# A change to a kernel

A Trainium2 kernel in raw Bass. Each change is traced through the code before it is run; then its result is given, and at the end why.

## The inputs

The reference program's inputs, by name, type and shape:

~~~text
x: float32 [16, 112, 256]
ctx_1024: float32 [16, 375, 256]
fside_BxSxS2_0: float32 [16, 112, 375]
mask_BxSxS2_ik1: int32 [16, 112, 375]
g_xattn: float32 [1]
g_ffn: float32 [1]
L0_xattn_wq_k: float32 [256, 256]
L0_xattn_wq_b: float32 [256]
L0_xattn_wk_k: float32 [256, 256]
L0_xattn_wk_b: float32 [256]
L0_xattn_wv_k: float32 [256, 256]
L0_xattn_wv_b: float32 [256]
L0_xattn_wo_k: float32 [256, 256]
L0_xattn_wo_b: float32 [256]
L0_ffn_norm_weight: float32 [256]
L0_ffn_router_w: float32 [8, 256]
L0_ffn_sw1: float32 [256, 1024]
L0_ffn_sb1: float32 [1024]
L0_ffn_sw2: float32 [1024, 256]
L0_ffn_sb2: float32 [256]
L0_ffn_ew1: float32 [8, 256, 1024]
L0_ffn_eb1: float32 [8, 1024]
L0_ffn_ew2: float32 [8, 1024, 256]
L0_ffn_eb2: float32 [8, 256]
~~~

## The kernel

This version passes the check below. Parts that the changes do not touch are left out, as marked.

~~~python
from contextlib import ExitStack
import concourse.bass as bass
from concourse import mybir
F32, F16, I32 = mybir.dt.float32, mybir.dt.float16, mybir.dt.int32
ALU = mybir.AluOpType
ACT = mybir.ActivationFunctionType
AX = mybir.AxisListType
P = 128
B, S, D = 16, 112, 256
S2, H = 375, 16
DH = D // H
T = B * S
NT = T // P
NTP = 8
KC = 3
KP = S2 // KC
ND = D // P
E, F = 8, 1024
NF = F // P
TILE = 256
ST = T // TILE
RT = (2 * T + E * (TILE - 1)) // TILE
ZT = -(-(RT + 2) // (B - 2))
ROWS = ZT * (B - 2) * TILE
assert ROWS >= (RT + 2) * TILE
RW = 2 * D + 4
YPAD = 4
YROWS = YPAD + 2 * T
SMALLS = 9
PROBS = 8
PREP = 4
BIAS_TILES = 2
LEAD = 3
ZEROS = B - 2
QB = 4
QC = B // QB
Q_TILES = [range(-(-c * QB * S // P), -(-(c + 1) * QB * S // P)) for c in range(QC)]
W_ORDER = (1, 0, 2, 3)
HI, LO = 0, 1
PASSES = ((HI, HI), (HI, LO), (LO, HI))
ORDER = [h + d for h in range(0, H, 4) for d in (0, 2, 1, 3)]
SLOT = 64
STACK = 3 * DH
Q_PARTS, K_PARTS = (HI, LO, HI), (HI, HI, LO)
BACK = 2
LN_EPS, RMS_EPS = 1e-5, 1e-8
BIG = 3.0e38
def flamingo_block(nc, x, ctx, gp, mask, g_xattn, g_ffn, wq, bq, wk, bk, wv, bv, wo, bo, nw, router,
# ... lines 49 to 51 left out
    k_scratch = nc.dram_tensor("k_scratch", (B, H, STACK, S2), F16, kind="Internal").ap()
    q_scratch = nc.dram_tensor("q_scratch", (H, STACK, T), F16, kind="Internal").ap()
    x_sent = nc.dram_tensor("x_sent", (ROWS, RW), F16, kind="Internal").ap()
    y_back = nc.dram_tensor("y_back", (YROWS, D), F32, kind="Internal").ap()
    with ExitStack() as st:
        def sb(name, shape, dt):
            return st.enter_context(nc.sbuf_tensor(name, shape, dt))
        def sem(name):
            return st.enter_context(nc.semaphore(name))
# ... lines 61 to 118 left out
        before = sb("before", [P, 2, NTP + NT, E], F32)
# ... lines 120 to 134 left out
        PAD = 2 * DH
# ... lines 136 to 138 left out
        NX = 2 * ND * F // 2 // D
        y_sb = sb("y_sb", [P, TILE // P, D], F32)
        zero = y_sb[:, :, :].rearrange("p a d -> p (a d)").bitcast(F16)
        ps = st.enter_context(nc.psum_tensor("ps", [P, 8, 512], F32))
        SC, PT, OB, PR = (0, 1), (2, 3), (4, 5), (6, 7)
# ... lines 144 to 185 left out
        SC_FREE, PROBS_FREE, PT_FREE, AT_FREE, O_FREE, Y_FREE = 2, PROBS, 2, 2, 2, 1
        def bank(n, rows, cols):
            return ps[0:rows, n, 0:cols]
        POOL_HEADS = (0, 4, 8, 12)
        NPOOL, NDVE = len(POOL_HEADS), H - len(POOL_HEADS)
        def by_pool(n):
            return sum(m <= n for m in POOL_HEADS)
        def by_dve(n):
            return n + 1 - by_pool(n)
        def turned_ctx(k):
            return ps[:, PR[k], 0:KC * P].bitcast(F16).rearrange("p (a c n) -> p a c n", a=2, c=KC)
        def turned_sums(p):
            return ps[:, OB[p], 256:256 + ND * S].rearrange("p (c q) -> p c q", c=ND)
# ... lines 199 to 202 left out
            def load_x(n):
                rows = slice(n * half * P, (n + 1) * half * P)
                sp.dma_start(x_sb[:, n * half:(n + 1) * half], x_rows[rows].rearrange("(i p) d -> p i d", p=P)).then_inc(in_x[n], 16)
            def load_attention_weights(n):
                sp.dma_start(wstage[:, n], w_of[n].rearrange("(c p) n -> p c n", p=P)).then_inc(in_w[n], 16)
            def load_context(b, p):
                sp.dma_start(ctx_in[:, p], ctx[bass.ds(b, 1)].rearrange("a (c p) d -> p (a c) d", p=KP)).then_inc(in_ctx[p], 16)
            def load_mask(b, p):
                sp.dma_start(mask_in[:, p], mask[bass.ds(b, 1)].rearrange("a q k -> q (a k)")).then_inc(in_mask[p], 16)
            def load_group_prob(b, p):
                sp.dma_start(gp_in[:, p], gp[bass.ds(b, 1)].rearrange("a q k -> q (a k)")).then_inc(in_gp[p], 16)
# ... lines 214 to 251 left out
            def load_weights(e):
                if e > 0:
                    sp.wait_ge(w1_lo, e + 1)
                sp.dma_start(w1s[:, :, :], ew1[e].rearrange("(c p) f -> p c f", p=P)).then_inc(in_w1, 16)
                if e > 0:
                    sp.wait_ge(w2_lo, e + 1)
                sp.dma_start(w2s[:, :, :], ew2[e].rearrange("(c p) d -> p c d", p=P)).then_inc(in_w2, 16)
            restack_keys(0, 0)
            sp.wait_ge(gap_zero, 1)
            def restack_queries(c):
                cols = slice(c * QB * S, (c + 1) * QB * S)
                sp.wait_ge(q_hi, ND * (c + 1))
                sp.wait_ge(q_lo, ND * (c + 1))
                for m in range(ND):
                    for n, a in enumerate(Q_PARTS):
                        sp.dma_start(q_scratch[m * H // ND:(m + 1) * H // ND, n * DH:(n + 1) * DH, cols], qT[:, a, m, cols]).then_inc(q_out, 16)
                sp.wait_ge(q_out, 96 * (c + 1))
                for par in range(2):
                    sp.dma_start(q_stack[par * SLOT:par * SLOT + STACK, :, cols],
                                 q_scratch[:, :, cols].rearrange("(j e) r t -> e r j t", e=2)[par]).then_inc(q_in[c], 16)
            restack_queries(0)
            sp.wait_ge(sent_zero, 1)
            def send_zeros(t):
                sp.dma_start(x_sent[bass.ds(t * ZT * TILE, ZT * TILE)].rearrange("(a p) c -> p a c", p=P),
                             zero[:, 0:RW].unsqueeze(1).to_broadcast([P, ZT * TILE // P, RW])).then_inc(z_done, 16)
            def next_sides(t, p):
                next_t = sp.compute_val(t + 1)
                sp.wait_ge(in_x[0], 16)
                sp.wait_ge(ctx_lo, next_t)
                sp.wait_ge(neg_made, next_t)
                load_context(t + 2, p)
                load_mask(t + 2, p)
            def step(t, p, more=True):
                if not (isinstance(t, int) and t == 0):
                    turned, used = sp.compute_val(7 * t), sp.compute_val(NPOOL * t)
                    sp.wait_ge(in_x[0], 16)
                    sp.wait_ge(prep_mm, turned)
                    sp.wait_ge(gp_times, used)
                    load_group_prob(t + 1, 1 - p)
                restack_keys(t + 1, 1 - p)
                if more:
                    next_sides(t + 1, 1 - p)
                if isinstance(t, int) and t + 1 < QC:
                    restack_queries(t + 1)
                if isinstance(t, int) and t + 1 == QC:
                    sp.wait_ge(small_T, 2)
                    sp.dma_start(w1s[:, :, :], sw1.rearrange("(c p) f -> p c f", p=P)).then_inc(in_w1, 16)
                    sp.wait_ge(w_lo, 4)
                    sp.dma_start(w2s[:, :, :], sw2.rearrange("(c p) d -> p c d", p=P)).then_inc(in_w2, 16)
                if more:
                    send_zeros(t)
# ... lines 303 to 336 left out
        def _(pool):
# ... lines 338 to 347 left out
            def make_neg(b, p, n):
                loaded = pool.compute_val(16 * n)
                pool.wait_ge(consts, 4)
                pool.wait_ge(in_mask[p], loaded)
                pool.tensor_scalar(neg[:, p], mask_in[:, p], 1.0e9, -1.0e9, ALU.mult, ALU.add).then_inc(neg_made, 1)
            def take_queries(b, p, part):
                rows, pairs = slice(0, SLOT + STACK), slice(part * H // 4, (part + 1) * H // 4)
                pool.tensor_copy(qb[rows, p, pairs], q_stack[rows, pairs, bass.ds(b * S, S)]).then_inc(qb_made, 1)
            def context_high(b, p, n, turned, chunks):
                loaded = pool.compute_val(16 * n)
                pool.wait_ge(consts, 4)
                pool.wait_ge(in_ctx[p], loaded)
                if turned is not None:
                    pool.wait_ge(prep_mm, turned)
                pool.tensor_copy(ctx_pair[:, HI, chunks], ctx_in[:, p, chunks]).then_inc(ctx_hi, chunks.stop - chunks.start)
            def context_low(b, p):
                now = pool.compute_val(KC * b + KC)
                pool.wait_ge(consts, 4)
                pool.wait_ge(ctx_hi, now)
                pool.tensor_tensor(ctx_pair[:, LO], ctx_in[:, p], ctx_pair[:, HI], ALU.subtract).then_inc(ctx_lo, 1)
# ... lines 368 to 389 left out
            def times_group_prob(t, n, p, loaded=None):
                now = pool.compute_val(H * t + n + 1)
                pool.wait_ge(consts, 4)
                if loaded is not None:
                    loaded = pool.compute_val(16 * loaded)
                    pool.wait_ge(in_gp[p], loaded)
                pool.wait_ge(exp_made, now)
                pool.tensor_tensor(probs[:, n % PROBS], probs[:, n % PROBS], gp_in[:, p], ALU.mult).then_inc(gp_times, 1)
            def step(t, p, own, ahead, more=True, last=False):
                for k, n in enumerate(POOL_HEADS):
                    times_group_prob(t, n, p, own if k == 0 else None)
                    if k == 0 and more:
                        turned = pool.compute_val(7 * t + 9)
                        context_high(t + 2, p, own + 1, turned, slice(0, 2))
                    if k == 1 and more:
                        context_high(t + 2, p, own + 1, turned, slice(2, KC))
                    if k == 1 and not last:
                        done = pool.compute_val(H * t + SC_FREE)
                        pool.wait_ge(consts, 4)
                        pool.wait_ge(sc_read, done)
                        make_neg(t + 1, 1 - p, ahead)
                    if k == 2 and more:
                        context_low(t + 2, p)
                    if not more:
                        first = (k + (len(POOL_HEADS) if last else 0)) * BIAS_TILES
                        if first < NT:
                            tiles = slice(first, min(first + BIAS_TILES, NT))
                            pool.tensor_tensor(x_sb[:, tiles], x_sb[:, tiles],
                                               bo_bc[:, :].unsqueeze(1).to_broadcast([P, tiles.stop - first, D]), ALU.add).then_inc(resid, 1)
                    if k in (2, 3) and not last:
                        take_queries(t + 1, 1 - p, k - 2)
# ... lines 421 to 434 left out
            def split_low(n, p):
                pool.wait_ge(w1_hi, n + 1)
                pool.tensor_tensor(w1[:, p, LO], w1s[:, :, :], w1[:, p, HI], ALU.subtract).then_inc(w1_lo, 1)
                pool.wait_ge(w2_hi, n + 1)
                pool.tensor_tensor(w2[:, p, LO], w2s[:, :, :], w2[:, p, HI], ALU.subtract).then_inc(w2_lo, 1)
# ... lines 440 to 451 left out
            for e in range(E):
                first = pool.value_load(tile_of[0:1, e:e + 1], min_val=e, max_val=RT)
                end = pool.value_load(tile_of[0:1, e + 1:e + 2], min_val=e + 1, max_val=RT)
                if e + 1 < E:
                    split_low(e + 2, e % 2)
                with pool.Fori(first, end) as r:
                    made, gone = pool.compute_val(2 * r + 2 * ST + 4), pool.compute_val(32 * r + 32)
                    pool.wait_ge(consts, 4)
                    pool.wait_ge(y_made, made)
                    for a in range(TILE // P):
                        pool.indirect_dma_start(y_back[:, :], bass.IndirectOffsetOnAxis(ap=dest[:, a:a + 1], axis=0),
                                                y_sb[:, a], None).then_inc(y_out, 16)
                    pool.wait_ge(consts, 4)
                    pool.wait_ge(y_out, gone)
                    pool.sem_inc(y_free, 1)
        @block.scalar
        def _(act):
            def weights_high(n):
                act.wait_ge(in_w[n], 16)
                act.activation(wpair[:, n, HI], wstage[:, n], ACT.Copy, scale=0.25 if n == 0 else 1.0).then_inc(w_hi, 1)
            def turned_high(tiles):
                for i in tiles:
                    act.wait_ge(xn_T, i + 1)
                    act.activation(xnT[:, HI, :, i * P:(i + 1) * P], bank(i % 4, P, D).rearrange("p (c t) -> p c t", c=ND),
                                   ACT.Copy).then_inc(xn_hi, 1)
            def queries_high(c):
                for m in range(ND):
                    act.wait_ge(q_mm, ND * c + m + 1)
                    act.activation(qT[:, HI, m, c * QB * S:(c + 1) * QB * S], bank(OB[m], P, QB * S), ACT.Identity,
                                   bias=bcol[:, m:m + 1]).then_inc(q_hi, 1)
            def prep_piece(b, k, p):
                act.wait_ge(prep_mm, 7 * b + k + 1)
                if k < 2:
                    act.activation(ctxT[:, :, k].rearrange("p a (c n) -> p a c n", c=KC), turned_ctx(k)[:, :, :, 0:KP],
                                   ACT.Copy).then_inc(prep_act, 1)
                elif k < 4:
                    if not (isinstance(b, int) and b == 0):
                        act.wait_ge(k_out, 96 * b)
                    act.activation(kT[:, HI, k - 2], bank(PR[k - 2], P, S2), ACT.Identity,
                                   bias=bcol[:, k:k + 1]).then_inc(prep_act, 1)
                elif k == 6:
                    act.activation(gpT[:, p], bank(PR[1], KP, KC * S).rearrange("p (c q) -> p c q", c=KC), ACT.Copy).then_inc(prep_act, 1)
                elif k == 4:
                    if isinstance(b, int) and b == 0:
                        act.wait_ge(pad_zero, 2)
                    act.activation(head_columns(p, 0, 2), bank(PR[1], KP, 2 * D).rearrange("p (c h d) -> p c h d", c=2, h=H),
                                   ACT.Copy).then_inc(prep_act, 1)
                else:
                    act.activation(head_columns(p, 2, 3), bank(PR[0], KP, D).rearrange("p (c h d) -> p c h d", c=1, h=H),
                                   ACT.Copy).then_inc(prep_act, 1)
            def head_columns(p, first, end):
                return values_pad[p][:, first:end, 0:H * PAD].rearrange("p c (h e) -> p c h e", h=H)[:, :, :, DH:PAD]
            def take_sums(t, p):
                act.wait_ge(rT_mm, t + 1)
                act.wait_ge(o_read, t + O_FREE)
                act.activation(rT[:, :, :], turned_sums(p), ACT.Copy).then_inc(rT_made, 1)
            def split_out(t):
                act.wait_ge(o_read, t + 1 + O_FREE)
                act.activation(oT[:, HI, :, bass.ds(t * S, S)], o32[:, :, :], ACT.Copy).then_inc(oT_hi, 1)
            weights_high(W_ORDER[0])
            act.wait_ge(small_T, 1)
            act.activation(bcol[:, 0:2], bank(PR[0], P, 4)[:, 0:2], ACT.Copy, scale=0.25).then_inc(small_out, 1)
            act.activation(bcol[:, 2:4], bank(PR[0], P, 4)[:, 2:4], ACT.Copy).then_inc(small_out, 1)
            weights_high(W_ORDER[1])
            act.wait_ge(dve_ask, 1)
            act.activation(nrm[:, 1], nrm[:, 0], ACT.Sqrt).then_inc(act_gave, 1)
            for k in range(4):
                prep_piece(0, k, 0)
            turned_high(Q_TILES[0])
            turned_high(Q_TILES[1])
            queries_high(0)
            weights_high(W_ORDER[2])
            weights_high(W_ORDER[3])
            act.wait_ge(in_small, 16 * SMALLS)
            act.activation(bv_pair[:, HI], bv_in[:, :], ACT.Copy).then_inc(w_hi, 1)
            for c in range(1, QC):
                if c + 1 < QC:
                    turned_high(Q_TILES[c + 1])
                queries_high(c)
            for k in range(4, 7):
                prep_piece(0, k, 0)
            act.wait_ge(small_T, 3)
            act.activation(b1[:, :, :], bank(PT[0], P, NF * (E + 1)).rearrange("p (f e) -> p f e", f=NF), ACT.Copy).then_inc(small_out, 1)
            act.activation(routerT[:, HI], bank(PT[1], P, ND * E).rearrange("p (c e) -> p c e", c=ND), ACT.Copy).then_inc(small_out, 1)
            act.activation(gates[:, :], gates[:, :], ACT.Tanh).then_inc(act_gave, 1)
            def copy_probs(t, n):
                act.wait_ge(pt_made, 16 * t + n + 1 + PROBS_FREE)
                act.wait_ge(av_made, 8 * t + n // 2 - 1 + AT_FREE)
                act.activation(probsT[:, n % 4], bank(PT[n % 2], KP, KC * S).rearrange("p (c q) -> p c q", c=KC), ACT.Copy).then_inc(pt_copied, 1)
            pieces = {0: 1, 3: 2, 5: 3, 11: 4, 13: 5, 14: 6}
            def step(t, p, first=False, t_next=True, t_after=True):
                act.wait_ge(rr_made, t + 1)
                for n in range(H):
                    act.wait_ge(sc_read, 16 * t + n + 1 + SC_FREE)
                    act.activation(probs[:, n % PROBS], probs[:, n % PROBS], ACT.Exp, bias=negmax[:, p, n:n + 1], scale=-1.0,
                                   accum_out=rowsum[:, p, ORDER[n]:ORDER[n] + 1]).then_inc(exp_made, 1)
                    if n - LEAD + 1 in POOL_HEADS:
                        copy_probs(t, n - LEAD + 1)
                    if t_next and n in pieces:
                        prep_piece(t + 1, pieces[n], 1 - p)
                    if t_after and n == H - 1:
                        prep_piece(t + 2, 0, p)
                    if n == 6 and not first:
                        take_sums(t - 1, 1 - p)
                    if n == 10 and not first:
                        split_out(t - 1)
            prep_piece(1, 0, 1)
            step(0, 0, first=True)
            with act.Fori(0, B // 2 - 2) as i:
                step(2 * i + 1, 1)
                step(2 * i + 2, 0)
            step(B - 3, 1)
            step(B - 2, 0, t_after=False)
            step(B - 1, 1, t_next=False, t_after=False)
            take_sums(B - 1, 1)
            split_out(B - 1)
            act.wait_ge(in_w1, 16)
            act.activation(w1[:, 0, HI], w1s[:, :, :], ACT.Copy).then_inc(w1_hi, 1)
            act.wait_ge(in_w2, 16)
            act.activation(w2[:, 0, HI], w2s[:, :, :], ACT.Copy).then_inc(w2_hi, 1)
            act.wait_ge(dve_ask, 2)
            act.activation(nrm[:, 1], nrm[:, 0], ACT.Sqrt).then_inc(act_gave, 1)
            def turned(i):
                act.wait_ge(n2_T, i + 1)
                act.activation(x2T[:, :, :, i * P:(i + 1) * P].rearrange("p a c t -> p (a c) t"),
                               ps[:, i % 4, 0:D].bitcast(F16).rearrange("p (c t) -> p c t", t=P), ACT.Copy).then_inc(n2_Ts, 1)
            act.wait_ge(root_made, 1)
            for i in range(NT):
                act.wait_ge(n2_made, i + 1)
                act.activation(xpair[:, i, 0:D], xn2[:, i], ACT.Copy, scale=nrm[:, 2, i:i + 1]).then_inc(n2_hi, 1)
                if i >= 2:
                    turned(i - 2)
            turned(NT - 2)
            turned(NT - 1)
            def split_high(n, p):
                act.wait_ge(in_w1, 16 * n + 16)
                act.activation(w1[:, p, HI], w1s[:, :, :], ACT.Copy).then_inc(w1_hi, 1)
            def activate(i, e):
                for f in range(NF):
                    act.wait_ge(h_mm, NF * i + (f | 1) + 1)
                    act.activation(hid32[:, f], ps[:, f // 2 % 4, f % 2 * TILE:(f % 2 + 1) * TILE], ACT.Relu,
                                   bias=b1[:, f, e:e + 1]).then_inc(h_relu, 1)
            def take_tile(r):
                act.wait_ge(xT_mm, r + 1)
                act.activation(xT[:, :, :], ps[:, 6, 0:2 * TILE].bitcast(F16).rearrange("p (c t) -> p c t", c=2 * ND),
                               ACT.Copy).then_inc(xT_made, 1)
            def load_tile(r):
                act.dma_start(xin[:, :, :], x_sent[bass.ds(r * TILE, TILE)].rearrange("(a p) c -> p a c", p=P)).then_inc(x_in, 16)
            activate(0, E)
            split_high(1, 1)
            with act.Fori(1, ST) as i:
                activate(i, E)
            act.wait_ge(dve_ask, 3)
            act.activation(top[:, 6:8], top[:, 6:8], ACT.Exp, scale=-1.0).then_inc(act_gave, 1)
            take_tile(0)
            act.wait_ge(words_taken, 1)
            load_tile(1)
            act.wait_ge(tiles_made, 1)
            for e in range(E):
                first = act.value_load(tile_of[0:1, e:e + 1], min_val=e, max_val=RT)
                end = act.value_load(tile_of[0:1, e + 1:e + 2], min_val=e + 1, max_val=RT)
                if e + 1 < E:
                    split_high(e + 2, e % 2)
                with act.Fori(first, end) as r:
                    activate(r + ST, e)
                    take_tile(r + 1)
                    taken = act.compute_val(r + 2)
                    act.wait_ge(consts, 3)
                    act.wait_ge(words_taken, taken)
                    load_tile(r + 2)
            loaded = act.compute_val(end * 16 + 32)
            act.wait_ge(consts, 3)
            act.wait_ge(x_in, loaded)
        @block.tensor
        def _(pe):
            pe.wait_ge(consts, 3)
            pe.wait_ge(in_bias, 32)
            pe.transpose(bank(PR[0], P, 4), bcol_in[:, :], ident[0:4, 0:4]).then_inc(small_T, 1)
            def turn_x(tiles):
                for i in tiles:
                    pe.wait_ge(xn_made, i + 1)
                    if i >= 4:
                        pe.wait_ge(xn_lo, i - 3)
                    for c in range(ND):
                        mm = pe.transpose(ps[:, i % 4, c * P:(c + 1) * P], xn[:, i % NX, c * P:(c + 1) * P], ident[:, :])
                    mm.then_inc(xn_T, 1)
            def queries(c):
                pe.wait_ge(w_lo, 2)
                pe.wait_ge(xn_hi, Q_TILES[c].stop)
                pe.wait_ge(xn_lo, Q_TILES[c].stop)
                for m in range(ND):
                    if c > 0:
                        pe.wait_ge(q_lo, ND * (c - 1) + m + 1)
                    parts = [(w, a, k) for k in range(ND) for w, a in PASSES]
                    for j, (w, a, k) in enumerate(parts):
                        mm = pe.matmul(bank(OB[m], P, QB * S), wpair[:, 0, w, k, m * P:(m + 1) * P],
                                       xnT[:, a, k, c * QB * S:(c + 1) * QB * S], start=(j == 0), stop=(j == len(parts) - 1))
                    mm.then_inc(q_mm, 1)
            def turn_ctx(b, k):
                if k == 0:
                    pe.wait_ge(ctx_lo, b + 1)
                    if isinstance(b, int) and b == 0:
                        pe.wait_ge(small_out, 2)
                    else:
                        pe.wait_ge(prep_act, 7 * b - 1)
                elif not (isinstance(b, int) and b == 0):
                    pe.wait_ge(prep_act, 7 * b)
                for a in range(2):
                    for c in range(KC):
                        mm = pe.transpose(turned_ctx(k)[:, a, c, 0:KP], ctx_pair[:, a, c, k * P:(k + 1) * P], ident16[0:KP, 0:KP])
                mm.then_inc(prep_mm, 1)
            def keys(b, m, part):
                if part == 0:
                    pe.wait_ge(prep_act, 7 * b + 2)
                    if isinstance(b, int) and b == 0 and m == 0:
                        pe.wait_ge(w_lo, 1)
                for j, (w, a) in enumerate(PASSES):
                    mm = pe.matmul(bank(PR[m], P, S2), wpair[:, 1, w, part, m * P:(m + 1) * P], ctxT[:, a, part],
                                   start=(part == 0 and j == 0), stop=(part == 1 and j == 2))
                if part == 1:
                    mm.then_inc(prep_mm, 1)
            def turn_gp(b, p, n):
                pe.wait_ge(in_gp[p], 16 * n)
                pe.wait_ge(prep_act, 7 * b + 5)
                for c in range(KC):
                    mm = pe.transpose(ps[0:KP, PR[1], c * S:(c + 1) * S], gp_in[:, p, c * KP:(c + 1) * KP], ident[0:S, 0:S])
                mm.then_inc(prep_mm, 1)
            def vals(b, c, part):
                if c == 0 and part == 0:
                    pe.wait_ge(prep_lo, 2 * b + 2)
                    if isinstance(b, int) and b == 0:
                        pe.wait_ge(w_lo, 5)
                        pe.wait_ge(consts, 4)
                to = ps[0:KP, PR[0] if c == 2 else PR[1], c % 2 * D:c % 2 * D + D]
                if part == 0:
                    for a in range(2):
                        pe.matmul(to, ones16[0:1, 0:KP], bv_pair[0:1, a], start=(a == 0), stop=False)
                for j, (a, w) in enumerate(PASSES):
                    mm = pe.matmul(to, ctxT[:, a, part, c * KP:(c + 1) * KP], wpair[:, 2, w, part], start=False, stop=(part == 1 and j == 2))
                if part == 1 and c > 0:
                    mm.then_inc(prep_mm, 1)
            def prep_slot(b, n, p, loads):
                if n < 2:
                    turn_ctx(b, n)
                elif 3 <= n < 7:
                    keys(b, (n - 3) // 2, (n - 3) % 2)
                elif 9 <= n < 15:
                    vals(b, (n - 9) // 2, (n - 9) % 2)
                elif n == 15:
                    turn_gp(b, p, loads)
            def turn_sums(t, p):
                pe.wait_ge(rr_made, t + 1 + O_FREE)
                for c in range(ND):
                    mm = pe.transpose(turned_sums(p)[:, c], rrow[:, c * H // ND:(c + 1) * H // ND].rearrange("q h d -> q (h d)"),
                                      ident[0:S, 0:S])
                mm.then_inc(rT_mm, 1)
            def scores(t, n, p, loaded=None):
                h = ORDER[n]
                if n % (H // ND) == 0:
                    pe.wait_ge(k_in[p][n // (H // ND)], loaded)
                    pe.wait_ge(qb_made, 2 * t + 1 + n // (H // ND))
                pe.wait_ge(sc_read, 16 * t + n + 1)
                rows = slice(h % 2 * SLOT, h % 2 * SLOT + STACK)
                pe.matmul(bank(SC[n % 2], S, S2), qb[rows, p, h // 2], kst[rows, p, h // 2], start=True, stop=True).then_inc(sc_made, 1)
            def turn_probs(t, n):
                if n in POOL_HEADS:
                    pe.wait_ge(gp_times, NPOOL * t + by_pool(n))
                else:
                    pe.wait_ge(exp_made, 16 * t + n + 1)
                if n - 2 in POOL_HEADS:
                    pe.wait_ge(pt_copied, NPOOL * t + by_pool(n - 2))
                else:
                    pe.wait_ge(pt_read, NDVE * t + by_dve(n - 2) + PT_FREE)
                for c in range(KC):
                    mm = pe.transpose(ps[0:KP, PT[n % 2], c * S:(c + 1) * S], probs[:, n % PROBS, c * KP:(c + 1) * KP], ident[0:S, 0:S])
                mm.then_inc(pt_made, 1)
            def values(t, n, p):
                if n == 0:
                    pe.wait_ge(o_read, t + 1)
                    pe.wait_ge(prep_act, 7 * t + 7)
                pe.wait_ge(pt_read, NDVE * t + by_dve(n + 1) + PT_FREE)
                if n in POOL_HEADS or n + 1 in POOL_HEADS:
                    pe.wait_ge(pt_copied, NPOOL * t + by_pool(n + 1))
                for c in range(KC):
                    for k in (n, n + 1):
                        h = ORDER[k]
                        half, row = h // (H // ND), h % (H // ND) // 2 * PAD
                        first = h * PAD + (DH if h % 2 == 0 else 0)
                        mm = pe.matmul(ps[row:row + PAD, OB[p], half * S:(half + 1) * S], values_pad[p][:, c, first:first + PAD],
                                       probsT[:, k % 4, c], start=(h % 2 == 0 and c == 0), stop=(h % 2 == 1 and c == KC - 1))
                mm.then_inc(av_made, 1)
            pe.sem_inc(pt_made, PROBS_FREE)
            pe.sem_inc(av_made, AT_FREE)
            for n in range(7):
                prep_slot(0, n, 0, 1)
            turn_x(Q_TILES[0])
            for c in range(QC):
                if c + 1 < QC:
                    turn_x(Q_TILES[c + 1])
                queries(c)
            for n in range(7, H):
                prep_slot(0, n, 0, 1)
            pe.wait_ge(in_small, 16 * SMALLS)
            pe.wait_ge(xn_lo, NT)
            for f in range(NF):
                mm = pe.transpose(ps[:, PT[0], f * (E + 1):(f + 1) * (E + 1)], b1_in[:, f * P:(f + 1) * P], ident[0:E + 1, 0:E + 1])
            mm.then_inc(small_T, 1)
            for c in range(ND):
                mm = pe.transpose(ps[:, PT[1], c * E:(c + 1) * E], r_in[:, c * P:(c + 1) * P], ident[0:E, 0:E])
            mm.then_inc(small_T, 1)
            for n in range(LEAD + 1):
                scores(0, n, 0, 32)
            for n in range(PREP):
                prep_slot(1, n, 1, 1)
            def step(t, p, loads, loaded, loaded_next, first=False, t_next=True, t_after=True):
                for n in range(H):
                    turn_probs(t, n)
                    ahead = n + LEAD + 1
                    if ahead < H:
                        scores(t, ahead, p, loaded)
                    elif t_next:
                        scores(t + 1, ahead - H, 1 - p, loaded_next)
                    if n % 2 == 0:
                        if n > 0:
                            values(t, n - 2, p)
                        elif not first:
                            values(t - 1, H - 2, 1 - p)
                    if n == 3 and not first:
                        turn_sums(t - 1, 1 - p)
                    if n + PREP < H and t_next:
                        prep_slot(t + 1, n + PREP, 1 - p, loads)
                    if n + PREP >= H and t_after:
                        prep_slot(t + 2, n + PREP - H, p, None)
            pe.wait_ge(small_out, 4)
            pe.wait_ge(w_lo, 6)
            step(0, 0, 1, 32, 32, first=True)
            with pe.Fori(0, B // 2 - 2) as i:
                step(2 * i + 1, 1, i + 2, i * 32 + 32, i * 32 + 64)
                step(2 * i + 2, 0, i + 2, i * 32 + 64, i * 32 + 64)
            step(B - 3, 1, B // 2, 32 * B // 2 - 32, 32 * B // 2)
            step(B - 2, 0, B // 2, 32 * B // 2, 32 * B // 2, t_after=False)
            step(B - 1, 1, None, 32 * B // 2, None, t_next=False, t_after=False)
            values(B - 1, H - 2, 1)
            turn_sums(B - 1, 1)
            pe.wait_ge(oT_hi, B)
            pe.wait_ge(oT_lo, B)
            for i in range(NT):
                if i >= 2:
                    pe.wait_ge(x2_made, i - 1)
                parts = [(a, w, k) for k in range(ND) for a, w in PASSES]
                for j, (a, w, k) in enumerate(parts):
                    mm = pe.matmul(bank(OB[i % 2], P, D), oT[:, a, k, i * P:(i + 1) * P], wpair[:, 3, w, k],
                                   start=(j == 0), stop=(j == len(parts) - 1))
                mm.then_inc(pj_mm, 1)
            def route(i):
                pe.wait_ge(n2_Ts, i + 1)
                parts = [(a, w, k) for k in range(ND) for a in range(2) for w in range(2)]
                for j, (a, w, k) in enumerate(parts):
                    mm = pe.matmul(ps[:, PR[1], P + i * E:P + (i + 1) * E], x2T[:, a, k, i * P:(i + 1) * P], routerT[:, w, k],
                                   start=(j == 0), stop=(j == len(parts) - 1))
                mm.then_inc(rl_mm, 1)
            for i in range(NT):
                pe.wait_ge(n2_hi, i + 1)
                pe.wait_ge(n2_lo, i + 1)
                if i >= 4:
                    pe.wait_ge(n2_Ts, i - 3)
                for c in range(2 * ND):
                    mm = pe.transpose(ps[:, i % 4, 0:D].bitcast(F16)[:, c * P:(c + 1) * P], xpair[:, i, c * P:(c + 1) * P], ident16[:, :])
                mm.then_inc(n2_T, 1)
                if i >= 3:
                    route(i - 3)
            for i in range(NT - 3, NT):
                route(i)
            def turn_tile(r):
                pe.wait_ge(x_in, 16 * r + 16)
                for a in range(TILE // P):
                    for c in range(2 * ND):
                        mm = pe.transpose(ps[:, 6, 0:2 * TILE].bitcast(F16)[:, c * TILE + a * P:c * TILE + (a + 1) * P],
                                          xin[:, a, c * P:(c + 1) * P], ident16[:, :])
                mm.then_inc(xT_mm, 1)
            def hidden(p, rows):
                for f in range(NF):
                    parts = [(w, a, k) for k in range(ND) for w, a in PASSES]
                    for j, (w, a, k) in enumerate(parts):
                        mm = pe.matmul(ps[:, f // 2 % 4, f % 2 * TILE:(f % 2 + 1) * TILE], w1[:, p, w, k, f * P:(f + 1) * P],
                                       rows(a, k), start=(j == 0), stop=(j == len(parts) - 1))
                    mm.then_inc(h_mm, 1)
            def results(i, p):
                for a in range(TILE // P):
                    pe.wait_ge(y_made, 2 * i + a + 1)
                    for f in range(NF):
                        if a == 0 and f % 2 == 0:
                            pe.wait_ge(h_split, (NF // 2) * i + f // 2 + 1)
                        for j, (u, w) in enumerate(PASSES):
                            mm = pe.matmul(ps[:, 4 + a, 0:D], hid[:, u, f, a * P:(a + 1) * P], w2[:, p, w, f],
                                           start=(f == 0 and j == 0), stop=(f == NF - 1 and j == 2))
                    mm.then_inc(y_mm, 1)
            def shared_tile(i):
                hidden(0, lambda a, k: x2T[:, a, k, bass.ds(i * TILE, TILE)])
                if isinstance(i, int) and i == 0:
                    rank_pairs()
                if isinstance(i, int) and i == ST - 1:
                    turn_tile(0)
                results(i, 0)
            def rank_pairs():
                pe.wait_ge(consts, 6)
                pe.wait_ge(cnt_made, 1)
                rk = bank(PR[1], P, NT * E)
                pe.matmul(rk, tri[:, :], count16[:, 0].rearrange("p i e -> p (i e)"), start=True, stop=False)
                pe.matmul(rk, ones16[:, :], count16[:, 1].rearrange("p i e -> p (i e)"), start=False, stop=True).then_inc(rank_mm, 1)
                pe.matmul(ps[:, PR[1], NT * E:(NT + 1) * E], ones16[:, :], count16[:, 2, 0], start=True, stop=True).then_inc(rank_mm, 1)
# ... lines 863 to 869 left out
            for e in range(E):
                first = pe.value_load(tile_of[0:1, e:e + 1], min_val=e, max_val=RT)
                end = pe.value_load(tile_of[0:1, e + 1:e + 2], min_val=e + 1, max_val=RT)
                p = (e + 1) % 2
                pe.wait_ge(w1_lo, e + 2)
                pe.wait_ge(w2_lo, e + 2)
                with pe.Fori(first, end) as r:
                    pe.wait_ge(xT_made, r + 1)
                    hidden(p, lambda a, k: xT[:, a * ND + k])
# ... lines 879 to 881 left out
        def _(dve):
            steps = [0]
            def then(ins):
                steps[0] += 1
                ins.then_inc(dve_step, 1)
                dve.wait_ge(dve_step, steps[0])
            def inverse_root(gave):
                dve.wait_ge(act_gave, gave)
                then(dve.reciprocal(nrm[:, 3], nrm[:, 1]))
                then(dve.tensor_tensor(nrm[:, 3], nrm[:, 3], nrm[:, 0], ALU.mult))
                then(dve.tensor_tensor(nrm[:, 3], nrm[:, 3], nrm[:, 1], ALU.add))
                then(dve.tensor_scalar(nrm[:, 3], nrm[:, 3], 0.5, None, ALU.mult))
                then(dve.reciprocal(nrm[:, 2], nrm[:, 3]))
# ... lines 895 to 903 left out
            def weights_low(n):
                dve.wait_ge(w_hi, W_ORDER.index(n) + 1)
                if n == 0:
                    dve.scalar_tensor_tensor(wpair[:, 0, LO], wstage[:, 0], 0.25, wpair[:, 0, HI], ALU.mult, ALU.subtract).then_inc(w_lo, 1)
                else:
                    dve.tensor_tensor(wpair[:, n, LO], wstage[:, n], wpair[:, n, HI], ALU.subtract).then_inc(w_lo, 1)
            def norm_x(tiles):
                for i in tiles:
                    if i >= NX:
                        dve.wait_ge(xn_T, i - NX + 1)
                    dve.tensor_scalar(xn[:, i % NX], x_sb[:, i], mv[:, i, 0:1], nrm[:, 2, i:i + 1], ALU.subtract, ALU.mult).then_inc(xn_made, 1)
            def turned_low(tiles):
                for i in tiles:
                    dve.wait_ge(xn_hi, i + 1)
                    cols = slice(i * P, (i + 1) * P)
                    dve.tensor_tensor(xnT[:, LO, :, cols], bank(i % 4, P, D).rearrange("p (c t) -> p c t", c=ND),
                                      xnT[:, HI, :, cols], ALU.subtract).then_inc(xn_lo, 1)
            def queries_low(c):
                for m in range(ND):
                    dve.wait_ge(q_hi, ND * c + m + 1)
                    cols = slice(c * QB * S, (c + 1) * QB * S)
                    dve.scalar_tensor_tensor(qT[:, LO, m, cols], bank(OB[m], P, QB * S), bcol[:, m:m + 1], qT[:, HI, m, cols],
                                             ALU.add, ALU.subtract).then_inc(q_lo, 1)
            def keys_low(b, m):
                dve.wait_ge(prep_act, 7 * b + 3 + m)
                dve.scalar_tensor_tensor(kT[:, LO, m], bank(PR[m], P, S2), bcol[:, 2 + m:3 + m], kT[:, HI, m],
                                         ALU.add, ALU.subtract).then_inc(prep_lo, 1)
            weights_low(W_ORDER[0])
            weights_low(W_ORDER[1])
            inverse_root(1)
            norm_x(Q_TILES[0])
            for m in range(ND):
                keys_low(0, m)
            norm_x(Q_TILES[1])
            turned_low(Q_TILES[0])
            norm_x(Q_TILES[2])
            turned_low(Q_TILES[1])
            queries_low(0)
            weights_low(W_ORDER[2])
            weights_low(W_ORDER[3])
            dve.wait_ge(w_hi, 5)
            dve.tensor_tensor(bv_pair[:, LO], bv_in[:, :], bv_pair[:, HI], ALU.subtract).then_inc(w_lo, 1)
            for c in range(1, QC):
                if c + 2 < QC:
                    norm_x(Q_TILES[c + 2])
                if c + 1 < QC:
                    turned_low(Q_TILES[c + 1])
                queries_low(c)
            dve.wait_ge(small_out, 4)
            dve.tensor_tensor(routerT[:, LO], bank(PT[1], P, ND * E).rearrange("p (c e) -> p c e", c=ND), routerT[:, HI], ALU.subtract).then_inc(w_lo, 1)
            dve.wait_ge(act_gave, 2)
            dve.tensor_scalar(bo_bc[:, :], bo_bc[:, :], gates[:, 0:1], None, ALU.mult).then_inc(bo_made, 1)
            dve.sem_inc(sc_read, SC_FREE)
            dve.sem_inc(pt_read, PT_FREE)
            dve.sem_inc(o_read, O_FREE)
            dve.sem_inc(rr_made, O_FREE)
            def mask_scores(t, n, p):
                if n == 0:
                    dve.wait_ge(neg_made, t + 1)
                head = dve.compute_val(16 * t + n + 1)
                dve.wait_ge(neg_made, 1)
                dve.wait_ge(sc_made, head)
                dve.wait_ge(pt_made, head)
                dve.tensor_tensor_reduce(probs[:, n % PROBS], bank(SC[n % 2], S, S2), neg[:, p], -1.0, BIG, ALU.add, ALU.min,
                                         negmax[:, p, n:n + 1]).then_inc(sc_read, 1)
            def weigh(t, n, p):
                dve.wait_ge(pt_made, 16 * t + n + 1 + PROBS_FREE)
                dve.wait_ge(av_made, 8 * t + n // 2 - 1 + AT_FREE)
                dve.tensor_tensor(probsT[:, n % 4], bank(PT[n % 2], KP, KC * S).rearrange("p (c q) -> p c q", c=KC),
                                  gpT[:, p], ALU.mult).then_inc(pt_read, 1)
            def invert_sums(t, p):
                dve.wait_ge(exp_made, 16 * t + 16)
                if not (isinstance(t, int) and t == 0):
                    dve.wait_ge(rT_mm, t)
                dve.reciprocal(rinv[:, :], rowsum[:, p]).then_inc(ri_made, 1)
                dve.wait_ge(ri_made, t + 1)
                dve.tensor_copy(rrow[:, :, :], rinv[:, :].unsqueeze(2).to_broadcast([S, H, DH])).then_inc(rr_made, 1)
            def divide(t, p):
                dve.wait_ge(av_made, 8 * t + 8 + AT_FREE)
                dve.wait_ge(rT_made, t + 1)
                dve.tensor_tensor(o32[:, :, :], bank(OB[p], P, ND * S).rearrange("p (c q) -> p c q", c=ND), rT[:, :, :],
                                  ALU.mult).then_inc(o_read, 1)
            def split_out(t):
                dve.wait_ge(oT_hi, t + 1)
                cols = bass.ds(t * S, S)
                dve.tensor_tensor(oT[:, LO, :, cols], o32[:, :, :], oT[:, HI, :, cols], ALU.subtract).then_inc(oT_lo, 1)
            for n in range(LEAD):
                mask_scores(0, n, 0)
            def step(t, p, first=False, prep=True):
                for n in range(H):
                    if n + LEAD < H:
                        mask_scores(t, n + LEAD, p)
                    elif prep:
                        mask_scores(t + 1, n + LEAD - H, 1 - p)
                    if n not in POOL_HEADS:
                        weigh(t, n, p)
                    if prep and n in (1, 4):
                        keys_low(t + 1, n // 4)
                    if n == 2 and not first:
                        invert_sums(t - 1, 1 - p)
                    if n == 6 and not first:
                        divide(t - 1, 1 - p)
                    if n == 9 and not first:
                        split_out(t - 1)
            step(0, 0, first=True)
            with dve.Fori(0, B // 2 - 1) as i:
                step(2 * i + 1, 1)
                step(2 * i + 2, 0)
            step(B - 1, 1, prep=False)
            invert_sums(B - 1, 1)
            divide(B - 1, 1)
            split_out(B - 1)
            for i in range(NT):
                dve.wait_ge(pj_mm, i + 1)
                if i == 0:
                    dve.wait_ge(resid, -(-NT // BIAS_TILES))
                dve.scalar_tensor_tensor(x_sb[:, i], bank(OB[i % 2], P, D), gates[:, 0:1], x_sb[:, i], ALU.mult, ALU.add).then_inc(x2_made, 1)
                if i >= 1:
                    dve.wait_ge(x2_made, i)
                    dve.bn_stats(stats[:, i - 1], x_sb[:, i - 1])
            dve.wait_ge(x2_made, NT)
            then(dve.bn_stats(stats[:, NT - 1], x_sb[:, NT - 1]))
            for i in range(NT):
                last = dve.bn_aggr(mv[:, i], stats[:, i])
            then(last)
            then(dve.tensor_scalar(nrm[:, 4], mv[:, :, 1], LN_EPS, RMS_EPS, ALU.add, ALU.mult))
            dve.tensor_tensor(nrm[:, 0], nrm[:, 4], mv[:, :, 1], ALU.add).then_inc(dve_ask, 1)
            def center(tiles):
                for i in tiles:
                    dve.scalar_tensor_tensor(xn2[:, i], x_sb[:, i], mv[:, i, 0:1], nw_bc[:, :], ALU.subtract, ALU.mult).then_inc(n2_made, 1)
            center(range(2))
            inverse_root(3)
            dve.sem_inc(root_made, 1)
            center(range(2, NT))
            for i in range(NT):
                dve.wait_ge(n2_hi, i + 1)
                dve.scalar_tensor_tensor(xpair[:, i, D:2 * D], xn2[:, i], nrm[:, 2, i:i + 1], xpair[:, i, 0:D],
                                         ALU.mult, ALU.subtract).then_inc(n2_lo, 1)
            dve.wait_ge(rl_mm, NT)
            dve.wait_ge(sum_zero, E + 3)
            logit = ps[:, PR[1], P:P + NT * E].rearrange("p (i e) -> p i e", e=E)
            def spread(col):
                return col.unsqueeze(2).to_broadcast([P, NT, E])
            def choose(src, n):
                then(dve.tensor_reduce(top[:, n], src, AX.X, ALU.max))
                then(dve.tensor_tensor(rt[:, 3], src, spread(top[:, n]), ALU.is_equal))
                then(dve.tensor_tensor(rt[:, 3], rt[:, 3], order[:, :].unsqueeze(1).to_broadcast([P, NT, E]), ALU.mult))
                then(dve.tensor_reduce(top[:, 2 + n], rt[:, 3], AX.X, ALU.max))
                then(dve.tensor_tensor(rt[:, n], rt[:, 3], spread(top[:, 2 + n]), ALU.is_equal))
            def running(buf, n, pad, steps):
                for k in range(steps):
                    src, to = buf(k % 2), buf((k + 1) % 2)
                    then(dve.tensor_tensor(to[:, pad:pad + n], src[:, pad:pad + n], src[:, pad - 2 ** k:pad - 2 ** k + n], ALU.add))
            choose(logit, 0)
            then(dve.scalar_tensor_tensor(rt[:, 2], rt[:, 0], -BIG, logit, ALU.mult, ALU.add))
            choose(rt[:, 2], 1)
            then(dve.tensor_tensor(before[:, 0, NTP:NTP + NT], rt[:, 0], rt[:, 1], ALU.add))
            then(dve.tensor_copy(count16[:, 0], before[:, 0, NTP:NTP + NT]))
            running(lambda k: before[:, k], NT, NTP, 4)
            then(dve.tensor_copy(count16[:, 1], before[:, 0, NTP - 1:NTP - 1 + NT]))
            dve.tensor_copy(count16[:, 2, 0], before[:, 0, NTP + NT - 1]).then_inc(cnt_made, 1)
            dve.tensor_copy(xwords[:, :, 1], top[:, 2]).then_inc(word_made, 1)
            def place_pairs():
                dve.wait_ge(rank_mm, 2)
                then(dve.tensor_scalar(est_i[:, 0, :], ps[:, PR[1], NT * E:(NT + 1) * E], 1.0, float(TILE - 1), ALU.max, ALU.add))
                then(dve.tensor_scalar(est_i[:, 1, :], est_i[:, 0, :], TILE.bit_length() - 1, None, ALU.arith_shift_right))
                then(dve.tensor_copy(est[:, 0, E:2 * E], est_i[:, 1, :]))
                running(lambda k: est[:, k], E, E, 3)
                dve.tensor_copy(tile_of[:, 0:E + 1], est[:, 1, E - 1:2 * E]).then_inc(tiles_made, 1)
                then(dve.tensor_scalar(est[:, 4, 0:E], est[:, 1, E - 1:2 * E - 1], float(TILE), None, ALU.mult))
                then(dve.tensor_tensor(rt[:, 4], bank(PR[1], P, NT * E).rearrange("p (i e) -> p i e", e=E),
                                       est[:, 4, 0:E].unsqueeze(1).to_broadcast([P, NT, E]), ALU.add))
                then(dve.tensor_tensor(rt[:, 2:4], rt[:, 0:2], rt[:, 4].unsqueeze(1).to_broadcast([P, 2, NT, E]), ALU.mult))
                then(dve.tensor_reduce(top[:, 4:6], rt[:, 2:4], AX.X, ALU.add))
                dve.tensor_copy(slots[:, :, :], top[:, 4:6]).then_inc(slot_made, 1)
                dve.tensor_copy(top[:, 6:8], top[:, 0:2]).then_inc(dve_ask, 1)
            dve.sem_inc(y_made, 2)
            dve.sem_inc(y_free, Y_FREE)
            def split_hidden(i):
                for g in range(NF // 2):
                    two = slice(2 * g, 2 * g + 2)
                    dve.wait_ge(h_relu, NF * i + 2 * g + 2)
                    dve.tensor_copy(hid[:, HI, two], hid32[:, two]).then_inc(h_hi, 1)
                    dve.wait_ge(h_hi, (NF // 2) * i + g + 1)
                    dve.tensor_tensor(hid[:, LO, two], hid32[:, two], hid[:, HI, two], ALU.subtract).then_inc(h_split, 1)
            def split_high(n, p):
                dve.wait_ge(in_w2, 16 * n + 16)
                dve.tensor_copy(w2[:, p, HI], w2s[:, :, :]).then_inc(w2_hi, 1)
            def shared_tile(i):
                split_hidden(i)
                for a in range(TILE // P):
                    dve.wait_ge(y_mm, 2 * i + a + 1)
                    row = bass.ds(2 * i + a, 1)
                    dve.scalar_tensor_tensor(x_sb[:, row].rearrange("p a d -> p (a d)"), ps[:, 4 + a, 0:D], gates[:, 1:2],
                                             x_sb[:, row].rearrange("p a d -> p (a d)"), ALU.mult, ALU.add).then_inc(y_made, 1)
# ... lines 1099 to 1118 left out
            def take_words(r):
                dve.wait_ge(x_in, 16 * r + 16)
                dve.tensor_copy(words[:, :, :], xin[:, :, 2 * D:RW].bitcast(F32)).then_inc(words_taken, 1)
            take_words(0)
            dve.wait_ge(tiles_made, 1)
            for e in range(E):
                first = dve.value_load(tile_of[0:1, e:e + 1], min_val=e, max_val=RT)
                end = dve.value_load(tile_of[0:1, e + 1:e + 2], min_val=e + 1, max_val=RT)
                if e + 1 < E:
                    split_high(e + 2, e % 2)
                with dve.Fori(first, end) as r:
                    split_hidden(r + ST)
                    dve.wait_ge(words_taken, r + 1)
# ... lines 1132 to 1144 left out
_INS = ['x', 'ctx_1024', 'fside_BxSxS2_0', 'mask_BxSxS2_ik1', 'g_xattn', 'g_ffn', 'L0_xattn_wq_k', 'L0_xattn_wq_b',
# ... lines 1146 to 1148 left out
_OUTS = [((B, S, D), 'float32')]
def kernel(**inputs):
# ... lines 1151 to 1156 left out
    for name in _INS:
        a = _np.ascontiguousarray(inputs[name])
        arrays[f"in_{name}_dram"] = a
        args.append(nc.dram_tensor(f"in_{name}_dram", a.shape, _mybir.dt.from_np(a.dtype), kind="ExternalInput").ap())
    for i, (shape, dtype) in enumerate(_OUTS):
        dt = _mybir.dt.from_np(_np.dtype(dtype))
        args.append(nc.dram_tensor(f"out_{i}_dram", shape, dt, kind="ExternalOutput").ap())
# ... lines 1164 to 1168 left out
~~~

## The check

Each version is built for the chip and then run in the instruction-level simulator with its race detector on. The run must end, and the outputs must be finite and agree with the reference within bounds. A version can fail by a data race, a semaphore race, a deadlock, NaN or inf, wrong values, a read of memory that it has not written, or a refusal by the build. The simulator fills memory that was never written with NaN and refuses most reads of bytes that still belong to an earlier tile. The race detector takes semaphore waits and drains, with what follows from them, as order. Queue order serves between TensorE's matmuls and transposes, except in the row-tile case below; on another engine it does not order a compute instruction's write after an earlier compute instruction's read, whatever the distance. It also counts as data races, when nothing orders them, two engines on one PSUM bank and 32-partition quadrant, reads included; two matmuls from different row tiles of one tiling mode into one bank and quadrant; and two Pool instructions in which different Q7 cores both read or both write the same 16 partitions, the cores being counted from each operand's start partition. A wait on an engine's compute instruction covers its earlier compute instructions. Most reads of SBUF or PSUM bytes last written under another tensor's name are refused, padding included.

## Change 1, to the kernel above

~~~diff
--- before.py
+++ after.py
@@ -538,7 +538,7 @@
                 act.wait_ge(pt_made, 16 * t + n + 1 + PROBS_FREE)
                 act.wait_ge(av_made, 8 * t + n // 2 - 1 + AT_FREE)
                 act.activation(probsT[:, n % 4], bank(PT[n % 2], KP, KC * S).rearrange("p (c q) -> p c q", c=KC), ACT.Copy).then_inc(pt_copied, 1)
-            pieces = {0: 1, 3: 2, 5: 3, 11: 4, 13: 5, 14: 6}
+            pieces = {0: 1, 4: 2, 6: 3, 11: 4, 13: 5, 14: 6}
             def step(t, p, first=False, t_next=True, t_after=True):
                 act.wait_ge(rr_made, t + 1)
                 for n in range(H):
@@ -693,8 +693,8 @@
             def prep_slot(b, n, p, loads):
                 if n < 2:
                     turn_ctx(b, n)
-                elif 3 <= n < 7:
-                    keys(b, (n - 3) // 2, (n - 3) % 2)
+                elif 4 <= n < 8:
+                    keys(b, (n - 4) // 2, (n - 4) % 2)
                 elif 9 <= n < 15:
                     vals(b, (n - 9) // 2, (n - 9) % 2)
                 elif n == 15:
@@ -997,8 +997,8 @@
                         mask_scores(t + 1, n + LEAD - H, 1 - p)
                     if n not in POOL_HEADS:
                         weigh(t, n, p)
-                    if prep and n in (1, 4):
-                        keys_low(t + 1, n // 4)
+                    if prep and n in (2, 5):
+                        keys_low(t + 1, n // 5)
                     if n == 2 and not first:
                         invert_sums(t - 1, 1 - p)
                     if n == 6 and not first:
~~~

### Trace

1. The diff, in order.
 - Hunk 1 (`pieces`, scalar queue): pieces 2 and 3 of the next batch, the `kT[:, HI, ...]` copies out of `PR[0]` and `PR[1]`, move from n = 3, 5 to n = 4, 6. They wait on `prep_mm` and increment `prep_act`.
 - Hunk 2 (`prep_slot`, tensor queue): `keys` moves from slots 3..6 to slots 4..7, writing banks `PR[0]`, `PR[1]` and incrementing `prep_mm`. Slots 3 and 8 are now empty of work or remain so.
 - Hunk 3 (vector queue): `keys_low` moves from n = 1, 4 to n = 2, 5. The index becomes `n // 5`, and it increments `prep_lo`.

2. Indices. In hunk 2, n = 4, 5, 6, 7 give (m, part) = (0,0), (0,1), (1,0), (1,1), so all four halves are still issued. In hunk 3, 2 // 5 = 0 and 5 // 5 = 1, so both m values are kept. No shape or operand changes.

3. Steady state on the tensor queue: `if n + PREP < H and t_next: prep_slot(t + 1, n + PREP, ...)` with PREP = 4 puts the key slots at n = 0..3. Key 0 is finished at n = 1 and key 1 at n = 3. These lift `prep_mm` to 7(t+1)+3 and 7(t+1)+4, which pieces 2 and 3 await at scalar n = 4 and 6.

4. Can the later `keys_low` hold up `vals`? Slot 9 sits at tensor n = 5 and waits `prep_lo` 2(t+1)+2, from vector n = 5. That waits `prep_act` 7(t+1)+4, given by scalar n = 6.
 - Scalar n = 6 needs mask 6, issued at vector n = 3, which needs score 6, issued at tensor n = 2.
 - Ahead of the piece, `copy_probs(t, 4)` needs `turn_probs(t, 4)` at tensor n = 4 and `values(t, 0)` at tensor n = 2.
 - Vector n = 5 runs `weigh(t, 5)` first, which needs `turn_probs(t, 5)`, placed ahead of `prep_slot` in tensor n = 5.
 Every producer precedes the blocked point, so no cycle arises here.

5. Bank reuse: `vals` into `PR[0]`/`PR[1]` still follows `pe.wait_ge(prep_lo, 2 * b + 2)`, after both readers of the keys. That order survives the move.

6. The prologue uses the same function with a fixed range: `for n in range(7): prep_slot(0, n, 0, 1)`. By hand:
 - n = 0, 1: `turn_ctx`, `prep_mm` = 1, 2.
 - n = 2, 3: nothing.
 - n = 4: `keys(0, 0, 0)`, no increment.
 - n = 5: `keys(0, 0, 1)`, `prep_mm` = 3.
 - n = 6: `keys(0, 1, 0)`, part 0, no increment.
 Slot 7, `keys(0, 1, 1)`, now falls in `for n in range(7, H)`, which stands after `turn_x` and every `queries(c)`. Before the edit slot 6 carried that last half, so `prep_mm` reached 4 ahead of the queries.

7. Who needs 4 early? On the scalar queue `for k in range(4): prep_piece(0, k, 0)` precedes `turned_high(Q_TILES[0])`. For k = 3 it runs `act.wait_ge(prep_mm, 7 * b + k + 1)`, i.e. 4. With `prep_mm` at 3 the scalar queue stops, with `prep_act` at 3.

8. Can the tensor queue still reach slot 7? `Q_TILES[0]` is tiles 0..3 (ceil(448/128) = 4), and `Q_TILES[1]` is 4..6. Tiles 0..3 are turned from `xn_made`, with no need of the scalar queue beyond what has run. Then `turn_x(Q_TILES[1])` at i = 4 waits `xn_made` 5.
 - On the vector queue, `norm_x(Q_TILES[1])` comes after `keys_low(0, 1)`, which waits `prep_act` 7·0+3+1 = 4. That stays at 3, so `xn_made` stays at 4.
 - Also, i = 4 waits `xn_lo` 1, whose `turned_low` waits `xn_hi` 1, from the stopped scalar queue.
 - Also, `queries(0)` waits `xn_hi` 4 from the same queue.

9. Could another increment release `prep_mm`? Its printed increments are all in `turn_ctx`, `keys`, `vals` and `turn_gp` on the tensor queue, behind the block. The left-out tensor lines stand later in program order. The cycle is therefore: tensor waits for vector and scalar, vector waits for scalar, scalar waits for the tensor's slot 7. `restack_keys` is partly left out and does not bear on this.

10. Weighing: the main-loop moves are consistent, and no earlier race or build refusal appeared in the changed lines. The prologue cycle depends on no timing; it is met on every schedule before the first query projection. The forecast is a run that never ends, stuck at `prep_mm` 3 with `prep_piece(0, 3, 0)` awaiting 4.

Verdict before the run: it deadlocks (chance of passing: 2 in 100).

### Result

The version deadlocked.

~~~text
DeadlockException: Deadlock detected!
simulate(): machine quiescent with 32 timeline(s) still parked — deadlock:
  core 0 I-1555: parked on SemWait { wait: SyncWait { sync_type: semaphore, id: 142, ant_name: Some("prep_mm"), wait_mode: sem_ge_imm, wait_value: Some(4), wait_reg: None }, receive_overhead_ns: 8 }
  core 0 I-2871: parked on SemWait { wait: SyncWait { sync_type: semaphore, id: 124, ant_name: Some("xn_made"), wait_mode: sem_ge_imm, wait_value: Some(5), wait_reg: None }, receive_overhead_ns: 12 }
  core 0 I-654: parked on SemWait { wait: SyncWait { sync_type: semaphore, id: 132, ant_name: Some("q_in0"), wait_mode: sem_ge_imm, wait_value: Some(32), wait_reg: None }, receive_overhead_ns: 35 }
[cut]
~~~

## Trying a fix

Steps 6 to 9 found it: the `prep_mm` 4 wait is `prep_piece(0, 3, 0)`, `xn_made` 5 is `turn_x`, and `q_in0` 32 likely follows downstream. Both prologue ranges must split at 8, so that slot 7 precedes the queries. The message is cut.

~~~diff
--- before.py
+++ after.py
@@ -743,5 +743,5 @@
             pe.sem_inc(pt_made, PROBS_FREE)
             pe.sem_inc(av_made, AT_FREE)
-            for n in range(7):
+            for n in range(8):
                 prep_slot(0, n, 0, 1)
             turn_x(Q_TILES[0])
@@ -750,5 +750,5 @@
                     turn_x(Q_TILES[c + 1])
                 queries(c)
-            for n in range(7, H):
+            for n in range(8, H):
                 prep_slot(0, n, 0, 1)
             pe.wait_ge(in_small, 16 * SMALLS)
~~~

Slot 7 raises `prep_mm` to 4 before `turn_x`, and each slot is still issued once. It waits for nothing beyond what slot 6 already awaited. The remaining risk is a main-loop fault hidden by the prologue: slot 3 no longer waits `prep_act` 7b+2, but slot 6 and slot 4 do before their writes, and the later `keys_low` calls have producers placed earlier. A pass is expected. Chance of passing: 91 in 100.

The patched version passed the check.

The run confirms that key 1's last half before the queries cures the deadlock, and that the moved slots, pieces and `keys_low` calls pass together; no hunk ran alone, and no chip ran the patched version. The patch gives up no part of the change and adds no wait. "must split at 8" is too strong: slot 7 could also stand after `turn_x(Q_TILES[0])`, whose tiles 0..3 never await it. The lines that wait for `q_in0` are left out, but the printed increments of `q_in[0]`, in `restack_queries(0)`, stand behind waits on `q_hi` and `q_lo`, which the stopped scalar and vector queues do not raise; so the reading of it as downstream holds as far as the printed lines go.

## Why change 1 failed

The deciding rule comes from the code: each queue executes its waits in program order, so an increment placed behind a wait cannot release that wait, directly or through other queues. In the passing kernel the second half of key 1 was slot 6, inside the first prologue range, and so stood ahead of `turn_x`. A chip would hang too; the Trainium skill's page "Debugging Trainium Hangs" names unsatisfiable semaphore waits as a cause.

The trace in hindsight. Steps 6 to 9 decided it and hold, and they rest on printed lines; the left-out tensor lines stand after the block and could not release it. The failing run stopped before the steady state of step 4. The patched version keeps `keys_low` at n = 2 and 5 and ends its run, which agrees with that step's finding of no cycle.

To carry over. When work is shifted to a later slot of a numbered schedule, recount every fixed range that replays part of the schedule, such as a prologue's `range(7)`, and compare the increments it yields with what the other queues await before the remainder runs.
